# A change to a kernel

A Trainium2 kernel in raw Bass. Each change is traced through the code before it is run; then its result is given, and at the end why.

## The inputs

From the reference program:

~~~python
kernel_name = 'mk_perceiver_d1_seqx_r4_670a15'
~~~

The reference program's inputs, by name, type and shape:

~~~text
x: float32 [4, 256, 256]
ctx_1024: float32 [4, 4096, 256]
L0_xattn_w1_w: float32 [256, 256]
L0_xattn_w1_b: float32 [256]
L0_xattn_w2_w: float32 [256, 512]
L0_xattn_w2_b: float32 [256]
L0_attn_q_w: float32 [256, 256]
L0_attn_q_b: float32 [256]
L0_attn_k_w: float32 [256, 256]
L0_attn_k_b: float32 [256]
L0_attn_v_w: float32 [256, 256]
L0_attn_v_b: float32 [256]
L0_attn_o_w: float32 [256, 256]
L0_attn_o_b: float32 [256]
L0_ffn_gate_w: float32 [8, 256]
L0_ffn_wg: float32 [8, 1024, 256]
L0_ffn_wu: float32 [8, 1024, 256]
L0_ffn_wd: float32 [8, 256, 1024]
~~~

## The kernel

This version passes the check below. Parts that the changes do not touch are left out, as marked.

~~~python
import concourse.bass as bass
from concourse import mybir
from contextlib import ExitStack
F32 = mybir.dt.float32
F32R = mybir.dt.float32r
I32 = mybir.dt.int32
BF16 = mybir.dt.bfloat16
ALU = mybir.AluOpType
ACT = mybir.ActivationFunctionType
X_AXIS = mybir.AxisListType.X
P = 128
BATCH, NTOK, D = 4, 256, 256
KEYS = 4096
TOK = BATCH * NTOK
TILES = TOK // P
TPB = NTOK // P
DUOS = TILES // 2
DC = D // P
KT = KEYS // P
BANK = 512
TPG = BANK // P
CHUNKS = KEYS // BANK
PIECES = KEYS // BANK
PAIR = 2
PAIRS = KT // PAIR
HEADS, DH, WIN = 16, 16, 64
HPC = P // DH
SEEN = [P, P + WIN]
KEY0 = [0, P - WIN]
UNITS = [(t, hc) for t in range(2) for hc in range(DC)]
QUAD = 32
QUADS = P // QUAD
SIDES = 2
GROUPS = [SIDES * (t + 1) for t, _ in UNITS]
WORK = [(b, u) for b in range(BATCH) for u in range(len(UNITS))]
LOOK = 3
GROUP0 = [sum(GROUPS[v] for _, v in WORK[:n]) for n in range(len(WORK) + 1)]
E, INNER, TOPK = 8, 1024, 2
IC = INNER // P
MAT = D * INNER // P
NMAT = 3
MATGROUPS = MAT // BANK
SLOT_TILES = (TOK * TOPK + E * (P - 1)) // P
SLOTS = SLOT_TILES * P
SPARE = P // 2
# ... lines 46 to 51 stand in the diff
AHEAD = 4
EPS = 1e-5
LOWEST = -3.0e38
MASKED = -1.0e30
FIRST = 1
EPB = E // BATCH
PPB = EPB * NMAT
STEPS = MAT // BANK
KPI = 2
IPK = IC // KPI
def perceiver(nc, x, ctx, w1_w, w1_b, w2_w, w2_b, q_w, q_b, k_w, k_b, v_w, v_b, o_w, o_b,
              gate_w, wg, wu, wd, out):
    stack = ExitStack()
    with stack:
        def sb(name, cols, dt=F32):
            return stack.enter_context(nc.sbuf_tensor(name, [P, cols], dt))
        def sem(name):
            return stack.enter_context(nc.semaphore(name))
        up_dram = nc.dram_tensor("turned_up", [E, D, 2 * INNER], F32).ap()
        down_dram = nc.dram_tensor("turned_down", [E, P, MAT], F32).ap()
        x3_dram = nc.dram_tensor("normed_rows", [TOK + SPARE, D], F32).ap()
        y_dram = nc.dram_tensor("results_by_token", [RESULTS + P, D], F32).ap()
        region_a = sb("region_a", 2 * KT * D)
        region_s = sb("region_s", TPB * KEYS)
        region_w = sb("region_w", 4 * MAT)
        def cut(region, widths):
            at, parts = 0, []
            for w in widths:
                parts.append(region[:, at:at + w])
                at += w
            assert at <= region.shape[1], (at, region.shape)
            return parts
# ... lines 84 to 86 left out
        w_nat, w_turn = [w_nat0, w_nat1], [w_turn0, w_turn1]
        xn_f, xnT_f, w1T_f, w1_nat, w2_nat, q_nat, k_nat, v_nat, o_nat = cut(
            region_s, [TILES * D, DC * TOK, DC * D, DC * D, DC * 2 * D, DC * D, DC * D, DC * D, DC * D])
# ... lines 90 to 103 stand in the diff
        w_down = [region_a[:, (4 + n) * MAT:(5 + n) * MAT] for n in range(2)]
        x3n_f, x3nT_f, place_row_f, place_tile_f = cut(region_s, [TILES * D, DC * TOK, PICKS * P, PICKS * 2 * SLOT_TILES])
        x3n = x3n_f.rearrange("p (t d) -> p t d", t=TILES)
# ... lines 107 to 115 left out
        xr = xr_t[:, :].rearrange("p (t d) -> p t d", t=TILES)
        bfT_t = sb("bfT", DC * TOK)
        bfT = bfT_t[:, :].rearrange("p (c n) -> p c n", c=DC)
# ... lines 119 to 129 left out
        qwT = sb("qwT", DC * D)[:, :].rearrange("p (c n) -> p c n", c=DC)
        kwT = sb("kwT", DC * D)[:, :].rearrange("p (c n) -> p c n", c=DC)
        vwT = sb("vwT", DC * D)[:, :].rearrange("p (c n) -> p c n", c=DC)
# ... lines 133 to 135 left out
        zeros = sb("zeros", D + 1)[:, :]
        row_numbers, spare_row, way_base = sb("row_numbers", P), sb("spare_row", 1), sb("way_base", PICKS)
        mask = [sb(f"mask{t}", SEEN[t]) for t in range(TPB)]
        ident_b = sb("ident_bf16", P, BF16)
        mask_b = [sb(f"mask{t}_bf16", SIDES * SEEN[t], BF16) for t in range(TPB)]
        head_rows = sb("head_rows", HPC)
        side = sb("side_rows", SIDES)
        earlier = sb("earlier", P)
        ones = sb("ones", P)
        b1c = sb("b1_cols", DC)
# ... lines 146 to 152 stand in the diff
        mv = sb("ln_mean_var", TILES * 2)[:, :].rearrange("p (t s) -> p t s", t=TILES)
        sd = sb("ln_sd", TILES)
        rstd = sb("ln_rstd", TILES)
        cmax = sb("chunk_max", TPB * CHUNKS)[:, :].rearrange("p (t c) -> p t c", t=TPB)
        nmax = sb("neg_max", TPB)
# ... lines 158 to 167 stand in the diff
        above = above_f.rearrange("p (t e f) -> p t e f", t=TILES, e=E)
        ties = ties_f.rearrange("p (t e f) -> p t e f", t=TILES, e=E)
        lower_i = sb("lower_i", E * E)[:, :].rearrange("p (e f) -> p e f", e=E)
# ... lines 171 to 184 left out
        before = sb("chosen_before", TILES * E)[:, :].rearrange("p (t e) -> p t e", t=TILES)
# ... lines 186 to 189 left out
        first = sb("first_tile", E)
# ... lines 191 to 195 left out
        bank = [psum[:, n * BANK:(n + 1) * BANK] for n in range(8)]
# ... lines 197 to 200 left out
        w1_loaded, w2_loaded, small_loaded, biases_loaded = sem("w1_loaded"), sem("w2_loaded"), sem("small_loaded"), sem("biases_loaded")
# ... lines 202 to 204 left out
        w_stored = [sem(f"w_stored{n}") for n in range(2)]
        dve_step = sem("dve_step")
        var_ready, sd_ready, xn_ready = sem("var_ready"), sem("sd_ready"), sem("xn_ready")
# ... lines 208 to 212 left out
        scores_done, scores_out = sem("scores_done"), sem("scores_out")
        max_ready, exp_done = sem("max_ready"), sem("exp_done")
        probs_turned, probsT_high, probsT_ready = sem("probs_turned"), sem("probsT_high"), sem("probsT_ready")
        pv_done = sem("pv_done")
# ... lines 217 to 225 stand in the diff
        heads_ready = sem("heads_ready")
        p2c_done = sem("p2c_done")
# ... lines 228 to 249 left out
        def seen_scores(u):
            t = UNITS[u][0]
            return psum[:, 0:QUADS * BANK].rearrange("p (j n) -> p j n", j=QUADS)[:, :, 0:SIDES * SEEN[t]].rearrange(
                "p j (a k) -> p j a k", a=SIDES)
# ... lines 254 to 259 stand in the diff
            return cols.rearrange("p (h a) -> p h a", a=1).broadcast_to([P, HPC, SEEN[UNITS[u][0]]])
        small = [(w1_nat.rearrange("p (c n) -> p c n", c=DC), w1_w.rearrange("(c p) n -> p c n", p=P)),
                 (w2_nat.rearrange("p (c n) -> p c n", c=DC), w2_w.rearrange("(c p) n -> p c n", p=P)),
                 (q_nat.rearrange("p (c n) -> p c n", c=DC), q_w.rearrange("(c p) n -> p c n", p=P)),
# ... lines 264 to 274 stand in the diff
        def _(sp):
            for s in range(DUOS):
                sp.dma_start(xr[:, 2 * s:2 * s + 2, :], x.rearrange("b (t p) d -> p (b t) d", p=P)[:, 2 * s:2 * s + 2, :]).then_inc(x_loaded[s], 16)
# ... lines 278 to 282 left out
            def load_ctx(b, n, quarters):
                src = ctx[b].rearrange("(p t) d -> p t d", p=P)
# ... lines 285 to 370 left out
        def _(pool):
# ... lines 372 to 409 left out
            nc.gpsimd.affine_select(out=head_rows[:, :], in_=head_rows[:, :], compare_op=ALU.is_ge, fill=0.0, base=DH - 1,
                                    pattern=[[DH, HPC]], channel_multiplier=-1).then_inc(consts, 1)
            pool.wait_ge(consts, N_CONST)
            nc.gpsimd.tensor_copy(ident_b[:, :], ident[:, :]).then_inc(masks_ready, 1)
            for t in range(TPB):
                nc.gpsimd.tensor_copy(mask_b[t][:, :].rearrange("p (a k) -> p a k", a=SIDES),
                                      mask[t][:, :].rearrange("p (a k) -> p a k", a=1).broadcast_to([P, SIDES, SEEN[t]])).then_inc(masks_ready, 1)
# ... lines 417 to 427 stand in the diff
                        for q in range(4):
                            pool.wait_ge(ctx_loaded[n][q], (b // 2) * 16 + 16)
                    elif g >= 4:
                        pool.wait_ge(pv_done, b * PAIRS + g - 3 + FIRST)
# ... lines 432 to 438 left out
                    nc.gpsimd.tensor_tensor(val_lo[:, g % 4], ctx_sb[n][:, g * PAIR:(g + 1) * PAIR, :], val_hi[:, g % 4].bitcast(F32),
                                            ALU.subtract).then_inc(val_ready, 1)
# ... lines 441 to 454 stand in the diff
                    pool.wait_ge(xgT_ready, j - AHEAD + 1)
                pool.indirect_dma_start(
                    out=xg[n], out_offset=None,
                    in_=x3_dram, in_offset=bass.IndirectOffsetOnAxis(ap=token[:, j:j + 1], axis=0)).then_inc(xg_loaded[n], 16)
# ... lines 459 to 478 left out
        def _(act):
            def deviation(k, s):
                two = slice(2 * s, 2 * s + 2)
                act.wait_ge(var_ready, k * DUOS + s + 1)
                nc.scalar.activation(sd[:, two], mv[:, two, 1], ACT.Sqrt, bias=eps_c[:, :]).then_inc(sd_ready, 1)
            def turned_norm(k, dst, banks, done, at, out):
                deviation(k, 0)
                for s in range(DUOS):
                    if s + 1 < DUOS:
                        deviation(k, s + 1)
                    act.wait_ge(done, at + s)
                    copy(dst[:, :, 2 * s * P:(2 * s + 2) * P], bank[banks[s]].rearrange("p (c n) -> p c n", c=DC)).then_inc(out, 1)
            def copy(dst, src):
                return nc.scalar.activation(dst, src, ACT.Copy)
# ... lines 493 to 501 left out
            for s in range(4):
                act.wait_ge(setup_done, 8 + s)
                kc, half = s // 2, s % 2
                nc.scalar.activation(bfT[:, kc, half * BANK:(half + 1) * BANK], bank[(2, 7, 0, 1)[s]], ACT.Identity,
                                     bias=b1c[:, kc:kc + 1], scale=float(D) ** -0.5).then_inc(setup_act, 1)
            for s, dst in enumerate((qwT, kwT, vwT, owT)):
# ... lines 508 to 513 stand in the diff
                    def ctx_out(ch):
                        for c in range(DC):
                            act.wait_ge(ctx_turned, b * (CHUNKS * DC) + (ch * DC + c + 1))
                            if c == 0 and ch < 2:
                                act.wait_ge(pv_done, b * PAIRS + FIRST)
# ... lines 519 to 521 left out
                    def probs(k, t):
                        if k == 0:
                            act.wait_ge(max_ready, b * TPB + t + 1)
                        part = scores[t][:, k * (KEYS // PIECES):(k + 1) * (KEYS // PIECES)]
                        nc.scalar.activation(part, part, ACT.Exp, bias=nmax[:, t:t + 1],
                                             accum_out=lpart[:, t, k:k + 1]).then_inc(exp_done, 1)
                    def values_high(g):
                        if g < 4:
                            act.wait_ge(scores_done, b * (TPB * CHUNKS) + TPB * CHUNKS + FIRST)
                        else:
                            act.wait_ge(pv_done, b * PAIRS + g - 3 + FIRST)
# ... lines 533 to 538 stand in the diff
                    probs(1, 0)
                    for g in range(PAIRS):
                        act.wait_ge(probs_turned, b * PAIRS + g + 1 + FIRST)
                        act.wait_ge(pv_done, b * PAIRS + max(g - 1, 0) + FIRST)
                        copy(pT_hi[:, g % 2], probs_bank(g).rearrange("p (k n) -> p k n", k=PAIR)).then_inc(probsT_high, 1)
                        k = g // 2 + 1
                        if g % 2 == 0 and k < PIECES:
                            probs(k, 1)
                        elif g % 2 == 1 and k + 1 < PIECES:
# ... lines 548 to 565 stand in the diff
                nc.scalar.activation(seen_local(u), seen_local(u), ACT.Exp, scale=float(DH) ** -0.5).then_inc(local_exp, 1)
            def local_evict(n):
                b, u = WORK[n]
                for g in range(GROUPS[u]):
                    at = GROUP0[n] + g
                    act.wait_ge(local_turned, at + 1)
                    copy(pT[:, at % 4], bank[4 + at % 2].rearrange("p (k n) -> p k n", k=TPG)).then_inc(localT_ready, 1)
            def local_out(n):
# ... lines 574 to 587 stand in the diff
            nc.scalar.activation(act_pause[:, :], zeros[:, 0:1], ACT.Silu)
            def group_of(n, g):
                return w_up[n].rearrange("p (c m n) -> p m c n", m=2, c=DC)[:, g // 2, :, g % 2 * BANK:(g % 2 + 1) * BANK]
            def high(n, g):
                copy(w_hi[:, g % 3], group_of(n, g)).then_inc(high_ready, 1)
# ... lines 593 to 619 left out
        def _(dve):
            step = [0]
            def then(ins):
                step[0] += 1
                ins.then_inc(dve_step, 1)
                dve.wait_ge(dve_step, step[0])
            def statistics(k, s):
                two = range(2 * s, 2 * s + 2)
                for t in two:
                    last = nc.vector.bn_stats(bn[:, t, :], xr[:, t, :])
                then(last)
                for t in two:
                    last = nc.vector.bn_aggr(mv[:, t, :], bn[:, t, :])
                last.then_inc(var_ready, 1)
            def normalise(k, s, dst):
                two = slice(2 * s, 2 * s + 2)
                dve.wait_ge(sd_ready, k * DUOS + s + 1)
                then(nc.vector.reciprocal(rstd[:, two], sd[:, two]))
# ... lines 638 to 643 stand in the diff
                    statistics(k, s)
                    if s > 0:
                        normalise(k, s - 1, dst)
                normalise(k, DUOS - 1, dst)
            layer_norm(0, xn, lambda s: dve.wait_ge(x_loaded[s], 16))
            for s in range(4):
                dve.wait_ge(setup_done, 12 + s)
                part = xr[:, 2 * s:2 * s + 2, :]
                then(nc.vector.tensor_tensor(part, part, bank[3 + s].rearrange("p (t d) -> p t d", t=2), ALU.add))
                if s == 0:
# ... lines 654 to 667 stand in the diff
                            nc.vector.tensor_tensor(ctxT_lo[:, ch % 2, c, :], bank[4 * (ch % 2) + c], ctxT_hi[:, ch % 2, c, :].bitcast(F32),
                                                    ALU.subtract).then_inc(ctxT_ready, 1)
# ... lines 670 to 678 left out
                    def turn_weights(s):
                        k, part = s // STEPS, s % STEPS
                        at = b * PPB + k
# ... lines 682 to 684 left out
                        if k % NMAT < 2:
                            rows = w_nat[k % 2].rearrange("p (q b r) -> p b q r", b=STEPS * 2, r=QUAD)[:, 2 * part:2 * part + 2]
                            turned = w_turn[k % 2].rearrange("p (b q r) -> p b q r", b=STEPS * 2, r=QUAD)[:, 2 * part:2 * part + 2]
                        else:
                            rows = w_nat[k % 2].rearrange("p (c q j r) -> p q j c r", c=DC, q=STEPS, r=QUAD)[:, part]
                            turned = w_turn[k % 2].rearrange("p (q j c r) -> p q j c r", c=DC, q=STEPS, r=QUAD)[:, part]
                        nc.vector.transpose(turned, rows).then_inc(w_turned, 1)
                    for ch in range(CHUNKS):
                        if ch + 1 < CHUNKS:
                            ctx_low(b, ch + 1)
                        for t in range(TPB):
                            dve.wait_ge(scores_done, b * (CHUNKS * TPB) + (ch * TPB + t + 1) + FIRST)
                            nc.vector.tensor_scalar(scores[t][:, ch * BANK:(ch + 1) * BANK], bank[2 + t], 1.0, LOWEST, ALU.mult, ALU.max,
                                                    accum_out=cmax[:, t, ch:ch + 1]).then_inc(scores_out, 1)
                            if ch == CHUNKS - 1:
                                dve.wait_ge(scores_out, b * (CHUNKS * TPB) + ch * TPB + t + 1 + FIRST)
                                nc.vector.tensor_reduce(nmax[:, t:t + 1], cmax[:, t, :], axis=X_AXIS, op=ALU.max, negate=True).then_inc(max_ready, 1)
                        if ch + 1 < CHUNKS:
# ... lines 703 to 789 stand in the diff
                then(nc.vector.tensor_tensor(part, part, bank[s].rearrange("p (t d) -> p t d", t=2), ALU.add))
            layer_norm(2, x3n, output)
# ... lines 792 to 904 left out
        def _(pe):
            def turn(dst, src):
                return nc.tensor.transpose(dst, src, ident[0:src.shape[0], 0:src.shape[0]])
            def turn_two(k, s, src, dst):
                pe.wait_ge(xn_ready, k * TILES + 2 * s + 2)
                for c in range(DC):
                    for t in range(2):
                        last = turn(dst[:, (c * 2 + t) * P:(c * 2 + t + 1) * P], src[:, 2 * s + t, c * P:(c + 1) * P])
                return last
# ... lines 914 to 929 left out
            for s in range(4):
                kc, half = s // 2, s % 2
# ... lines 932 to 943 left out
            for s, nat in enumerate((q_nat, k_nat, v_nat, o_nat)):
                if s >= 2:
                    pe.wait_ge(setup_dve, s - 1)
# ... lines 947 to 952 stand in the diff
                    def turn_ctx(b, ch):
                        if ch % 2 == 0:
                            pe.wait_ge(ctx_loaded[b % 2][ch // 2], (b // 2) * 16 + 16)
# ... lines 956 to 975 left out
                        turn_ctx(0, 1)
                    for ch in range(CHUNKS):
# ... lines 978 to 983 stand in the diff
                            pe.wait_ge(exp_done, b * (TPB * PIECES) + (g // 2 + 1) * TPB)
                        if g >= 4:
                            pe.wait_ge(probsT_ready, b * PAIRS + g - 3 + FIRST)
                        for k in range(PAIR):
                            for t in range(TPB):
                                at = k * NTOK + t * P
                                last = turn(probs_bank(g)[:, at:at + P], scores[t][:, (g * PAIR + k) * P:(g * PAIR + k + 1) * P])
                        last.then_inc(probs_turned, 1)
                    def weigh(g):
                        pe.wait_ge(val_ready, b * PAIRS + g + 1)
# ... lines 994 to 999 stand in the diff
                                    last = nc.tensor.matmul(bank[6 + c][:, 0:NTOK], v[:, g % 4, k, c * P:(c + 1) * P], p[:, g % 2, k, :],
                                                            start=g == 0 and k == 0 and m == 0,
                                                            stop=g == PAIRS - 1 and k == PAIR - 1 and m == 2)
# ... lines 1003 to 1053 stand in the diff
            def local_turn(n, g):
                b, u = WORK[n]
                at = GROUP0[n] + g
                if at > 1:
                    pe.wait_ge(localT_ready, at - 1)
                for k, h, kt in blocks(u, g):
                    last = turn(bank[4 + at % 2][:, k * P:(k + 1) * P], local[u][:, h, kt * P:(kt + 1) * P])
                last.then_inc(local_turned, 1)
# ... lines 1062 to 1106 stand in the diff
                    for c in range(DC):
                        last = nc.tensor.matmul(bank[s][:, t * D:(t + 1) * D], headsT[:, c, (2 * s + t) * P:(2 * s + t + 1) * P],
                                                owT[:, c, :], start=c == 0, stop=c == DC - 1)
# ... lines 1110 to 1210 left out
~~~

## The check

Each version is built for the chip and then run in the instruction-level simulator with its race detector on. The run must end, and the outputs must be finite and agree with the reference within bounds. A version can fail by a data race, a semaphore race, a deadlock, NaN or inf, wrong values, a read of memory that it has not written, or a refusal by the build. The simulator fills memory that was never written with NaN and refuses most reads of bytes that still belong to an earlier tile.

## Change 1, to the kernel above

~~~diff
--- before.py
+++ after.py
@@ -46,6 +46,10 @@
 PICKS = TOPK * TILES
 RESULTS = TOK * TOPK
 WARM = 8
+KEPT = TPB * HEADS * QUAD
+FILLS = ["q", "k", "v"]
+LAST_ROOT, LAST_NORM, LAST_TURN = 1, 3, 5
+FILL_AT = {1: (2, 0), 2: (2, 1), 3: (2, 2), 6: (3, 0), 7: (3, 1), 8: (3, 2)}
 HIGH_ACT = [1, 5, 9, 13]
 LATE = 7
 EARLY = [1, 3]
@@ -90,14 +94,12 @@
         xn = xn_f.rearrange("p (t d) -> p t d", t=TILES)
         xnT = xnT_f.rearrange("p (c n) -> p c n", c=DC)
         w1T = w1T_f.rearrange("p (c n) -> p c n", c=DC)
-        qT_f, k_side_f, x2nT_f, sl0, sl1, sl2, sl3 = cut(region_a, [DC * TOK, SIDES * DC * TOK, DC * TOK] + [HPC * P] * 2 + [HPC * NTOK] * 2)
-        qT, x2nT = [r.rearrange("p (c n) -> p c n", c=DC) for r in (qT_f, x2nT_f)]
+        qT_f, k_side_f, v_wide_f, sl0, sl1, sl2, sl3 = cut(region_a, [DC * TOK, SIDES * DC * TOK, TILES * HEADS * QUAD] + [HPC * P] * 2 + [HPC * NTOK] * 2)
+        qT = qT_f.rearrange("p (c n) -> p c n", c=DC)
         k_side = k_side_f.rearrange("p (a c n) -> p a c n", a=SIDES, c=DC)
         local = [s.rearrange("p (h k) -> p h k", h=HPC) for s in (sl0, sl1, sl2, sl3)]
-        x2n_f, pT_f, _, headsT_f = cut(region_s, [TILES * D, 4 * BANK, DC * TOK, DC * TOK])
+        _, pT_f, _, headsT_f = cut(region_s, [TILES * D, 4 * BANK, DC * TOK, DC * TOK])
         pT = pT_f.rearrange("p (r k n) -> p r k n", r=4, k=TPG)
-        x2n = x2n_f.rearrange("p (t d) -> p t d", t=TILES)
-        v_wide_f, = cut(region_w, [TILES * HEADS * QUAD])
         v_wide = v_wide_f.rearrange("p (t h n) -> p t h n", t=TILES, h=HEADS)
         headsT = headsT_f.rearrange("p (c n) -> p c n", c=DC)
         w_up = [region_a[:, n * 2 * MAT:(n + 1) * 2 * MAT] for n in range(2)]
@@ -146,7 +148,7 @@
         qbc = sb("qb_cols", DC)
         kbc = sb("kb_cols", DC)
         b2r = sb("b2_rows", D)
-        vbr = sb("vb_rows", D)
+        vbc = sb("vb_cols", DC)
         obr = sb("ob_rows", D)
         eps_c = sb("eps", 1)
         bn = sb("ln_stats", TILES * 6)[:, :].rearrange("p (t s) -> p t s", t=TILES)
@@ -158,10 +160,13 @@
         lpart = sb("piece_sums", TPB * PIECES)[:, :].rearrange("p (t c) -> p t c", t=TPB)
         lsum = sb("sums", TPB)
         linv = sb("inv_sums", TPB)
-        oT = sb("cross_outT", DC * NTOK)[:, :].rearrange("p (c n) -> p c n", c=DC)
+        oT_t = sb("cross_outT", DC * NTOK)[:, :]
+        oT = oT_t.rearrange("p (c n) -> p c n", c=DC)
+        x2n = oT_t.rearrange("p (t d) -> p t d", t=TPB)
+        x2nT = bfT
         hmax, hsum, hinv = [sb(name, len(UNITS) * HPC)[:, :].rearrange("p (u h) -> p u h", u=len(UNITS))
                             for name in ("head_max", "head_sum", "head_inv")]
-        pause, kb_even = sb("pause", 1), sb("kb_even", DC)
+        pause, kb_side = sb("pause", 1), [sb(f"kb_side{a}", DC) for a in range(SIDES)]
         act_pause, pool_pause = sb("act_pause", 1), sb("pool_pause", PAIRS)
         lo = sb("logits", TILES * E)[:, :].rearrange("p (t e) -> p t e", t=TILES)
         above_f, ties_f, cmp23_f = cut(region_w[:, 4 * MAT - 2048:4 * MAT], [TILES * E * E] * 2 + [SLOT_TILES * (E - 1)])
@@ -217,9 +222,10 @@
         w_turned = sem("w_turned")
         oT_ready = sem("oT_ready")
         fused_done, x1_ready = sem("fused_done"), sem("x1_ready")
-        p2_done, proj_done, p2_act, p2_dve = sem("p2_done"), sem("proj_done"), sem("p2_act"), sem("p2_dve")
+        proj_done, proj_out = sem("proj_done"), sem("proj_out")
+        rstd_ready, x2_turned, x2T_ready, biased = sem("rstd_ready"), sem("x2_turned"), sem("x2T_ready"), sem("biased")
         zeroed = sem("zeroed")
-        masks_ready, sides_ready, k_odd = sem("masks_ready"), sem("sides_ready"), sem("k_odd")
+        masks_ready, sides_ready = sem("masks_ready"), sem("sides_ready")
         local_done, row_max, less_max, local_exp = sem("local_done"), sem("row_max"), sem("less_max"), sem("local_exp")
         row_sum, inv_ready, normed = sem("row_sum"), sem("inv_ready"), sem("normed")
         local_turned, localT_ready, localpv_done = sem("local_turned"), sem("localT_ready"), sem("localpv_done")
@@ -254,6 +260,10 @@
         def seen_local(u):
             t = UNITS[u][0]
             return local[u][:, :, KEY0[t]:KEY0[t] + SEEN[t]]
+        def values_of(b, a):
+            return v_wide[:, b * TPB:(b + 1) * TPB, a::SIDES, a * DH:(a + 1) * DH]
+        def values_from(part, a):
+            return part.rearrange("p (t h d) -> p t h d", t=TPB, d=DH)[:, :, a::SIDES, :]
         def by_quad(part):
             return part.rearrange("p (j a) k -> p j a k", a=SIDES)
         def over_keys(cols, u):
@@ -264,11 +274,10 @@
                  (k_nat.rearrange("p (c n) -> p c n", c=DC), k_w.rearrange("(c p) n -> p c n", p=P)),
                  (v_nat.rearrange("p (c n) -> p c n", c=DC), v_w.rearrange("(c p) n -> p c n", p=P)),
                  (o_nat.rearrange("p (c n) -> p c n", c=DC), o_w.rearrange("(c p) n -> p c n", p=P))]
-        biases = [(vbr[:, :], v_b.rearrange("(a n) -> a n", a=1).broadcast_to([P, D])),
-                  (obr[:, :], o_b.rearrange("(a n) -> a n", a=1).broadcast_to([P, D]))]
+        biases = [(obr[:, :], o_b.rearrange("(a n) -> a n", a=1).broadcast_to([P, D]))]
         for c in range(DC):
             biases.append((gwT[:, c, :], gate_w[:, c * P:(c + 1) * P].rearrange("e p -> p e")))
-        biases += [(cols[:, :], b.rearrange("(c p) -> p c", p=P)) for cols, b in ((qbc, q_b), (kbc, k_b))]
+        biases += [(cols[:, :], b.rearrange("(c p) -> p c", p=P)) for cols, b in ((qbc, q_b), (kbc, k_b), (vbc, v_b))]
         N_CONST = 14
         block = stack.enter_context(nc.Block())
         @block.sync
@@ -417,11 +426,27 @@
             def queries_high_part(i):
                 for m in range(2):
                     nc.gpsimd.tensor_copy(bf_hi[:, m], bfT[:, :, (2 * i + m) * NTOK:(2 * i + m + 1) * NTOK]).then_inc(queries_high, 1)
+            def rows_normed(b):
+                pool.wait_ge(rstd_ready, b + 1)
+                for t in range(TPB):
+                    at = b * TPB + t
+                    nc.gpsimd.tensor_scalar(x2n[:, t, :], xr[:, at, :], mv[:, at, 0:1], rstd[:, at:at + 1],
+                                            ALU.subtract, ALU.mult).then_inc(xn_ready, 1)
+                if b == 0:
+                    pool.wait_ge(biases_loaded, 16 * len(biases))
+                part = xr[:, b * TPB:(b + 1) * TPB, :]
+                pool.wait_ge(xn_ready, TILES + (b + 1) * TPB)
+                nc.gpsimd.tensor_tensor(part, part, obr[:, :].rearrange("p (a d) -> p a d", a=1).broadcast_to([P, TPB, D]),
+                                        ALU.add).then_inc(biased, 1)
             pool.wait_ge(setup_act, 11)
             queries_high_part(0)
             for b in range(BATCH):
                 n = b % 2
                 highs = PAIRS - len(HIGH_ACT)
+                if b > 0:
+                    rows_normed(b - 1)
+                if b == BATCH - 1:
+                    nc.gpsimd.memset(v_wide_f[:, 0:2 * KEPT], 0.0).then_inc(zeroed, 1)
                 for g in range(PAIRS):
                     if g == 0:
                         pool.wait_ge(scores_done, b * (TPB * CHUNKS) + TPB * CHUNKS + FIRST)
@@ -441,14 +466,14 @@
                     if n == 1 and b + 1 < BATCH and g == LATE:
                         queries_high_part((b + 1) // 2)
             pool.wait_ge(pv_done, BATCH * PAIRS + FIRST)
-            for n in range(2):
-                pool.wait_ge(w_stored[n], 16 * QUADS * E * NMAT // 2 + FIRST)
-            nc.gpsimd.memset(v_wide_f, 0.0).then_inc(zeroed, 1)
             for hc in range(DC):
                 nc.gpsimd.memset(local[DC + hc][:, :, 0:KEY0[1]], 0.0).then_inc(zeroed, 1)
+            nc.gpsimd.memset(v_wide_f[:, 2 * KEPT:], 0.0).then_inc(zeroed, 1)
             for n, (b, u) in enumerate(WORK):
                 pool.wait_ge(inv_ready, n + 1)
                 nc.gpsimd.tensor_tensor(seen_local(u), seen_local(u), over_keys(hinv[:, u, :], u), ALU.mult).then_inc(normed, 1)
+                if n == LAST_NORM:
+                    rows_normed(BATCH - 1)
             def gather_rows(j):
                 n = j % AHEAD
                 if j >= AHEAD:
@@ -508,6 +533,9 @@
                 act.wait_ge(setup_done, 16 + s)
                 copy(dst, bank[(2, 7, 3, 4)[s]].rearrange("p (c n) -> p c n", c=DC)).then_inc(setup_act, 1)
             nc.scalar.activation(act_pause[:, :], zeros[:, 0:1], ACT.Exp)
+            def rows_turned(b):
+                act.wait_ge(x2_turned, b + 1)
+                copy(x2nT[:, :, b * NTOK:(b + 1) * NTOK], bank[7].rearrange("p (c n) -> p c n", c=DC)).then_inc(x2T_ready, 1)
             for i in range(BATCH // 2):
                 for n in range(2):
                     b = i * 2 + n
@@ -533,6 +561,11 @@
                         copy(val_hi[:, g % 4], ctx_sb[n][:, g * PAIR:(g + 1) * PAIR, :]).then_inc(val_high_act, 1)
                     for ch in range(CHUNKS):
                         ctx_out(ch)
+                        if b > 0 and ch == 3:
+                            deviation(1, b - 1)
+                            nc.scalar.activation(act_pause[:, :], zeros[:, 0:1], ACT.Exp)
+                    if b > 0:
+                        rows_turned(b - 1)
                     probs(0, 0)
                     values_high(HIGH_ACT[0])
                     probs(0, 1)
@@ -548,18 +581,22 @@
                             probs(k + 1, 0)
                         if g + 1 in HIGH_ACT and g > 0:
                             values_high(g + 1)
-            turned_norm(1, x2nT, range(DUOS), p2_done, 1, p2_act)
-            act.wait_ge(biases_loaded, 16 * len(biases))
-            act.wait_ge(sides_ready, 1 + DC)
-            for s in range(4 * DC):
-                act.wait_ge(proj_done, s + 1)
-                half, c = s // (2 * DC), s % DC
-                cols = slice(half * BANK, (half + 1) * BANK)
-                if s // DC % 2 == 0:
-                    nc.scalar.activation(qT[:, c, cols], bank[(4 + s) % 8], ACT.Identity, bias=qbc[:, c:c + 1]).then_inc(p2_act, 1)
-                else:
-                    nc.scalar.activation(k_side[:, 0, c, cols], bank[(4 + s) % 8], ACT.Identity, bias=kb_even[:, c:c + 1],
-                                         scale=side[:, 0:1]).then_inc(p2_act, 1)
+            def project_out(b, f):
+                act.wait_ge(proj_done, b * len(FILLS) + f + 1)
+                cols = slice(b * NTOK, (b + 1) * NTOK)
+                for c in range(DC):
+                    part = bank[7][:, c * NTOK:(c + 1) * NTOK]
+                    if f == 0:
+                        last = nc.scalar.activation(qT[:, c, cols], part, ACT.Identity, bias=qbc[:, c:c + 1])
+                    elif f == 1:
+                        for a in range(SIDES):
+                            last = nc.scalar.activation(k_side[:, a, c, cols], part, ACT.Identity, bias=kb_side[a][:, c:c + 1],
+                                                        scale=side[:, a:a + 1])
+                    else:
+                        if c == 0:
+                            act.wait_ge(zeroed, 1 if b < 2 else 2 + DC)
+                        last = copy(values_of(b, c), values_from(bank[7], c))
+                last.then_inc(proj_out, 1)
             def local_softmax(n):
                 b, u = WORK[n]
                 act.wait_ge(less_max, n + 1)
@@ -574,14 +611,26 @@
                 b, u = WORK[n]
                 t, hc = UNITS[u]
                 act.wait_ge(localpv_done, n + 1)
-                copy(headsT[:, hc, b * NTOK + t * P:b * NTOK + (t + 1) * P], bank[6 + n % 2][:, 0:P]).then_inc(heads_ready, 1)
-            for n in range(LOOK):
-                local_softmax(n)
+                nc.scalar.activation(headsT[:, hc, b * NTOK + t * P:b * NTOK + (t + 1) * P], bank[6][:, 0:P], ACT.Identity,
+                                     bias=vbc[:, hc:hc + 1]).then_inc(heads_ready, 1)
+            local_softmax(0)
+            project_out(1, 0)
+            local_softmax(1)
+            project_out(1, 1)
+            project_out(1, 2)
+            local_softmax(2)
             for n in range(len(WORK)):
                 local_evict(n)
                 local_out(n)
                 if n + LOOK < len(WORK):
                     local_softmax(n + LOOK)
+                if n == LAST_ROOT:
+                    deviation(1, BATCH - 1)
+                    nc.scalar.activation(act_pause[:, :], zeros[:, 0:1], ACT.Exp)
+                if n == LAST_TURN:
+                    rows_turned(BATCH - 1)
+                if n in FILL_AT:
+                    project_out(*FILL_AT[n])
             turned_norm(2, x3nT, range(DUOS), p3_done, 1, p3_act)
             act.wait_ge(lm_ready, 1)
             nc.scalar.activation(ex, ex, ACT.Exp).then_inc(gate_exp, 1)
@@ -638,6 +687,10 @@
                 for t in range(2 * s, 2 * s + 2):
                     nc.vector.tensor_scalar(dst[:, t, :], xr[:, t, :], mv[:, t, 0:1], rstd[:, t:t + 1],
                                             ALU.subtract, ALU.mult).then_inc(xn_ready, 1)
+            def root_inverse(s):
+                two = slice(2 * s, 2 * s + 2)
+                dve.wait_ge(sd_ready, DUOS + s + 1)
+                nc.vector.reciprocal(rstd[:, two], sd[:, two]).then_inc(rstd_ready, 1)
             def layer_norm(k, dst, before):
                 for s in range(DUOS):
                     before(s)
@@ -654,14 +707,49 @@
                     dve.wait_ge(b2_loaded, 16)
                 nc.vector.tensor_tensor(part, part, b2r[:, :].rearrange("p (a d) -> p a d", a=1).broadcast_to([P, 2, D]),
                                         ALU.add).then_inc(setup_dve, 1)
-            step_at = step[0]
-            PER = 2
+            def key_sides():
+                dve.wait_ge(biases_loaded, 16 * len(biases))
+                then(nc.vector.tensor_reduce(side[:, :], head_rows[:, :].rearrange("p (j a) -> p a j", a=SIDES), axis=X_AXIS, op=ALU.add))
+                for a in range(SIDES):
+                    for c in range(DC):
+                        nc.vector.tensor_tensor(kb_side[a][:, c:c + 1], kbc[:, c:c + 1], side[:, a:a + 1], ALU.mult).then_inc(sides_ready, 1)
+                dve.wait_ge(sides_ready, SIDES * DC)
+            def first_queries():
+                dve.wait_ge(proj_done, 1)
+                for c in range(DC):
+                    last = nc.vector.tensor_scalar(qT[:, c, 0:NTOK], bank[2][:, c * NTOK:(c + 1) * NTOK], qbc[:, c:c + 1], None, ALU.add)
+                last.then_inc(proj_out, 1)
+            def first_keys():
+                dve.wait_ge(proj_done, 2)
+                for a in range(SIDES):
+                    for c in range(DC):
+                        last = nc.vector.tensor_scalar(k_side[:, a, c, 0:NTOK], bank[3][:, c * NTOK:(c + 1) * NTOK], kbc[:, c:c + 1], side[:, a:a + 1],
+                                                       ALU.add, ALU.mult)
+                last.then_inc(proj_out, 1)
+            def first_values():
+                dve.wait_ge(proj_done, 3)
+                dve.wait_ge(zeroed, 1)
+                for a in range(SIDES):
+                    last = nc.vector.tensor_copy(values_of(0, a), values_from(bank[2], a))
+                last.then_inc(proj_out, 1)
+            def local_max(n):
+                b, u = WORK[n]
+                dve.wait_ge(local_done, n + 1)
+                nc.vector.tensor_reduce(hmax[:, u, :], seen_scores(u), axis=X_AXIS, op=ALU.max).then_inc(row_max, 1)
+                if n >= len(UNITS):
+                    dve.wait_ge(local_turned, GROUP0[n - len(UNITS) + 1])
+                dve.wait_ge(row_max, n + 1)
+                nc.vector.tensor_tensor(by_quad(seen_local(u)), seen_scores(u), by_quad(over_keys(hmax[:, u, :], u)),
+                                        ALU.subtract).then_inc(less_max, 1)
+            def local_sum(n):
+                b, u = WORK[n]
+                dve.wait_ge(local_exp, n + 1)
+                nc.vector.tensor_reduce(hsum[:, u, :], seen_local(u), axis=X_AXIS, op=ALU.add).then_inc(row_sum, 1)
+                dve.wait_ge(row_sum, n + 1)
+                nc.vector.reciprocal(hinv[:, u, :], hsum[:, u, :]).then_inc(inv_ready, 1)
             for i in range(BATCH // 2):
                 for n in range(2):
                     b = i * 2 + n
-                    def then_b(ins, k):
-                        ins.then_inc(dve_step, 1)
-                        dve.wait_ge(dve_step, b * PER + (step_at + k))
                     def ctx_low(b, ch):
                         for c in range(DC):
                             dve.wait_ge(ctxT_high, b * (CHUNKS * DC) + (ch * DC + c + 1))
@@ -703,87 +791,57 @@
                             turn_weights(ch + sum(e < ch for e in EARLY))
                         if ch in EARLY:
                             turn_weights(ch + EARLY.index(ch) + 1)
+                        if b > 0 and ch == 2:
+                            root_inverse(b - 1)
                     def probs_low(g):
                         dve.wait_ge(probsT_high, b * PAIRS + g + 1)
                         nc.vector.tensor_tensor(pT_lo[:, g % 2], probs_bank(g).rearrange("p (k n) -> p k n", k=PAIR), pT_hi[:, g % 2].bitcast(F32),
                                                 ALU.subtract).then_inc(probsT_ready, 1)
                     early = CHUNKS - 1 + len(EARLY)
+                    if b == BATCH - 1:
+                        first_queries()
                     for g in range(PAIRS):
                         probs_low(g)
+                        if b == 1 and g == 2:
+                            key_sides()
+                        if b == BATCH - 1 and g == 0:
+                            first_keys()
+                        if b == BATCH - 1 and g == 2:
+                            first_values()
                         if early + g < PPB * STEPS:
                             turn_weights(early + g)
                         if n == 1 and b + 1 < BATCH and g == LATE + 2:
                             queries_low((b + 1) // 2)
                     dve.wait_ge(exp_done, b * (TPB * PIECES) + TPB * PIECES)
-                    then_b(nc.vector.tensor_reduce(lsum[:, :], lpart, axis=X_AXIS, op=ALU.add), 1)
-                    then_b(nc.vector.reciprocal(linv[:, :], lsum[:, :]), 2)
+                    then(nc.vector.tensor_reduce(lsum[:, :], lpart, axis=X_AXIS, op=ALU.add))
+                    then(nc.vector.reciprocal(linv[:, :], lsum[:, :]))
                     dve.wait_ge(pv_done, b * PAIRS + PAIRS + FIRST)
                     for c in range(DC):
                         last = nc.vector.tensor_copy(oT[:, c, :], bank[6 + c][:, 0:NTOK])
                     last.then_inc(oT_ready, 1)
                     if b + 1 < BATCH:
                         ctx_low(b + 1, 0)
+                    else:
+                        local_max(0)
                     dve.wait_ge(fused_done, b + 1)
                     for t in range(TPB):
                         part = xr[:, b * TPB + t, :]
                         last = nc.vector.scalar_tensor_tensor(out=part, in0=bank[6][:, t * D:(t + 1) * D], scalar=linv[:, t:t + 1], in1=part,
                                                               op0=ALU.mult, op1=ALU.add)
                     last.then_inc(x1_ready, 1)
-            step[0] += BATCH * PER
-            dve.wait_ge(x1_ready, BATCH + FIRST)
-            dve.wait_ge(probs_turned, BATCH * PAIRS + FIRST)
-            layer_norm(1, x2n, lambda s: None)
-            dve.wait_ge(xn_ready, 2 * TILES)
-            dve.wait_ge(biases_loaded, 16 * len(biases))
-            then(nc.vector.tensor_tensor(xr, xr, obr[:, :].rearrange("p (a d) -> p a d", a=1).broadcast_to([P, TILES, D]), ALU.add))
-            then(nc.vector.tensor_reduce(side[:, :], head_rows[:, :].rearrange("p (j a) -> p a j", a=SIDES), axis=X_AXIS, op=ALU.add))
-            nc.vector.tensor_copy(pause[:, :], zeros[:, 0:1]).then_inc(sides_ready, 1)
-            for c in range(DC):
-                nc.vector.tensor_tensor(kb_even[:, c:c + 1], kbc[:, c:c + 1], side[:, 0:1], ALU.mult).then_inc(sides_ready, 1)
-            def odd_keys(s):
-                half, c = s // (2 * DC), s % DC
-                dve.wait_ge(p2_act, 4 + s + 1)
-                nc.vector.tensor_scalar(k_side[:, 1, c, half * BANK:(half + 1) * BANK], bank[(4 + s) % 8], kbc[:, c:c + 1], side[:, 1:2],
-                                        ALU.add, ALU.mult).then_inc(k_odd, 1)
-            for s in (2, 3, 6, 7):
-                odd_keys(s)
-            def local_max(n):
-                b, u = WORK[n]
-                dve.wait_ge(local_done, n + 1)
-                nc.vector.tensor_reduce(hmax[:, u, :], seen_scores(u), axis=X_AXIS, op=ALU.max).then_inc(row_max, 1)
-                if n >= len(UNITS):
-                    dve.wait_ge(local_turned, GROUP0[n - len(UNITS) + 1])
-                dve.wait_ge(row_max, n + 1)
-                nc.vector.tensor_tensor(by_quad(seen_local(u)), seen_scores(u), by_quad(over_keys(hmax[:, u, :], u)),
-                                        ALU.subtract).then_inc(less_max, 1)
-            def local_sum(n):
-                b, u = WORK[n]
-                dve.wait_ge(local_exp, n + 1)
-                nc.vector.tensor_reduce(hsum[:, u, :], seen_local(u), axis=X_AXIS, op=ALU.add).then_inc(row_sum, 1)
-                dve.wait_ge(row_sum, n + 1)
-                nc.vector.reciprocal(hinv[:, u, :], hsum[:, u, :]).then_inc(inv_ready, 1)
-            def values(s):
-                dve.wait_ge(proj_done, 4 * DC + s + 1)
-                src = bank[(4 + 4 * DC + s) % 8].rearrange("p (t h d) -> p t h d", t=2, d=DH)
-                add = vbr[:, :].rearrange("p (a h d) -> p a h d", a=1, d=DH).broadcast_to([P, 2, HEADS, DH])
-                for a in range(SIDES):
-                    last = nc.vector.tensor_tensor(v_wide[:, 2 * s:2 * s + 2, a::SIDES, a * DH:(a + 1) * DH],
-                                                   src[:, :, a::SIDES, :], add[:, :, a::SIDES, :], ALU.add)
-                last.then_inc(p2_dve, 1)
-            dve.wait_ge(zeroed, 1 + DC)
-            local_max(0)
-            values(0)
-            values(1)
+                    dve.wait_ge(x1_ready, b + 1 + FIRST)
+                    statistics(1, b)
             local_max(1)
             local_sum(0)
-            values(2)
-            values(3)
             local_max(2)
             for n in range(len(WORK)):
                 if n + 1 < len(WORK):
                     local_sum(n + 1)
                 if n + LOOK < len(WORK):
                     local_max(n + LOOK)
+                if n == LAST_ROOT + 1:
+                    root_inverse(BATCH - 1)
+            dve.wait_ge(biased, BATCH)
             def output(s):
                 dve.wait_ge(p2c_done, s + 1)
                 part = xr[:, 2 * s:2 * s + 2, :]
@@ -947,6 +1005,36 @@
                 turn_weight(nat, D, 0, (2, 7, 3, 4)[s]).then_inc(setup_done, 1)
             pe.wait_ge(setup_act, 15)
             pe.wait_ge(setup_dve, 4)
+            def rows_turn(b):
+                pe.wait_ge(xn_ready, TILES + (b + 1) * TPB)
+                for c in range(DC):
+                    for t in range(TPB):
+                        last = turn(bank[7][:, (c * TPB + t) * P:(c * TPB + t + 1) * P], x2n[:, t, c * P:(c + 1) * P])
+                last.then_inc(x2_turned, 1)
+            def project(b, f, out):
+                cols = slice(b * NTOK, (b + 1) * NTOK)
+                for h in range(2):
+                    for c in range(DC):
+                        if f < 2:
+                            rows, w = (qwT, kwT)[f][:, c, h * P:(h + 1) * P], x2nT[:, c, cols]
+                        else:
+                            rows, w = x2nT[:, c, b * NTOK + h * P:b * NTOK + (h + 1) * P], vwT[:, c, :]
+                        last = nc.tensor.matmul(out[:, h * NTOK:(h + 1) * NTOK], rows, w, start=c == 0, stop=c == DC - 1)
+                last.then_inc(proj_done, 1)
+            def local_score(n):
+                b, u = WORK[n]
+                t, hc = UNITS[u]
+                if n > 0:
+                    pe.wait_ge(less_max, n)
+                wide = SIDES * SEEN[t]
+                for j in range(QUADS):
+                    nc.tensor.matmul(bank[j][:, 0:wide], ident_b[:, :], mask_b[t][:, :], start=True, stop=False)
+                first = b * NTOK + KEY0[t]
+                for j in range(QUADS):
+                    quad = slice(j * QUAD, (j + 1) * QUAD)
+                    last = nc.tensor.matmul(bank[j][:, 0:wide], qT[quad, hc, b * NTOK + t * P:b * NTOK + (t + 1) * P],
+                                            k_side[quad, :, hc, first:first + SEEN[t]], start=False, stop=True)
+                last.then_inc(local_done, 1)
             for i in range(BATCH // 2):
                 for n in range(2):
                     b = i * 2 + n
@@ -978,6 +1066,8 @@
                         pe.wait_ge(ctxT_ready, b * (CHUNKS * DC) + (ch + 1) * DC)
                         if ch + 2 < CHUNKS:
                             turn_ctx(b, ch + 2)
+                        if b > 0 and ch == CHUNKS - 2:
+                            rows_turn(b - 1)
                         score(ch)
                     def turn_probs(g):
                         if g % 2 == 0:
@@ -994,6 +1084,8 @@
                         pe.wait_ge(probsT_ready, b * PAIRS + g + 1 + FIRST)
                         if g == 0:
                             pe.wait_ge(x1_ready, b + FIRST)
+                            if b > 0:
+                                pe.wait_ge(x2T_ready, b)
                         for k in range(PAIR):
                             for c in range(DC):
                                 for m, (v, p) in enumerate(((val_lo, pT_hi), (val_hi, pT_lo), (val_hi, pT_hi))):
@@ -1003,51 +1095,33 @@
                             if k == 0 and g + 2 < PAIRS:
                                 turn_probs(g + 2)
                         last.then_inc(pv_done, 1)
+                    if b == BATCH - 1:
+                        pe.wait_ge(x2T_ready, 1)
+                        pe.wait_ge(scores_out, (b + 1) * (TPB * CHUNKS) - 1 + FIRST)
+                        project(0, 0, bank[2])
                     turn_probs(0)
                     turn_probs(1)
+                    if b == BATCH - 1:
+                        pe.wait_ge(scores_out, (b + 1) * (TPB * CHUNKS) + FIRST)
+                        project(0, 1, bank[3])
                     for g in range(PAIRS):
                         weigh(g)
+                        if b == BATCH - 1 and g == 0:
+                            pe.wait_ge(proj_out, 1)
+                            project(0, 2, bank[2])
                     if b + 1 < BATCH:
                         turn_ctx(b + 1, 0)
                         turn_ctx(b + 1, 1)
+                    else:
+                        pe.wait_ge(masks_ready, 1 + TPB)
+                        pe.wait_ge(proj_out, len(FILLS))
+                        local_score(0)
                     pe.wait_ge(oT_ready, b + 1)
                     for t in range(TPB):
                         for c in range(DC):
                             last = nc.tensor.matmul(bank[6][:, t * D:(t + 1) * D], oT[:, c, t * P:(t + 1) * P], w2T[:, DC + c, :],
                                                     start=c == 0, stop=c == DC - 1)
                     last.then_inc(fused_done, 1)
-            pe.wait_ge(x1_ready, BATCH + FIRST)
-            def project(s):
-                half, w, hc = s // (2 * DC), (qwT, kwT)[s // DC % 2], s % DC
-                if s >= 4:
-                    pe.wait_ge(p2_act, s - 3)
-                for c in range(DC):
-                    last = nc.tensor.matmul(bank[(4 + s) % 8], w[:, c, hc * P:(hc + 1) * P], x2nT[:, c, half * BANK:(half + 1) * BANK],
-                                            start=c == 0, stop=c == DC - 1)
-                last.then_inc(proj_done, 1)
-            for s in range(DUOS):
-                turn_two(1, s, x2n, bank[s]).then_inc(p2_done, 1)
-                if s >= 1:
-                    pe.wait_ge(p2_act, 2)
-                    project(s - 1)
-            pe.wait_ge(p2_act, 4)
-            for s in range(DUOS - 1, 4 * DC):
-                project(s)
-            pe.wait_ge(p2_act, 4 + 4 * DC)
-            def local_score(n):
-                b, u = WORK[n]
-                t, hc = UNITS[u]
-                if n > 0:
-                    pe.wait_ge(less_max, n)
-                wide = SIDES * SEEN[t]
-                for j in range(QUADS):
-                    nc.tensor.matmul(bank[j][:, 0:wide], ident_b[:, :], mask_b[t][:, :], start=True, stop=False)
-                first = b * NTOK + KEY0[t]
-                for j in range(QUADS):
-                    quad = slice(j * QUAD, (j + 1) * QUAD)
-                    last = nc.tensor.matmul(bank[j][:, 0:wide], qT[quad, hc, b * NTOK + t * P:b * NTOK + (t + 1) * P],
-                                            k_side[quad, :, hc, first:first + SEEN[t]], start=False, stop=True)
-                last.then_inc(local_done, 1)
             def blocks(u, g):
                 kt, a = g // SIDES, g % SIDES
                 return [(k, SIDES * k + a, kt) for k in range(TPG)]
@@ -1062,45 +1136,44 @@
             def local_weigh(n):
                 b, u = WORK[n]
                 t, hc = UNITS[u]
-                if n > 1:
-                    pe.wait_ge(heads_ready, n - 1)
+                if n > 0:
+                    pe.wait_ge(heads_ready, n)
+                else:
+                    pe.wait_ge(x1_ready, BATCH + FIRST)
                 for g in range(GROUPS[u]):
                     at = GROUP0[n] + g
                     pe.wait_ge(localT_ready, at + 1)
                     for k, h, kt in blocks(u, g):
-                        last = nc.tensor.matmul(bank[6 + n % 2][k * QUAD:(k + 1) * QUAD, 0:P], v_wide[:, b * TPB + kt, hc * HPC + h, :],
+                        last = nc.tensor.matmul(bank[6][k * QUAD:(k + 1) * QUAD, 0:P], v_wide[:, b * TPB + kt, hc * HPC + h, :],
                                                 pT[:, at % 4, k, :], start=g == 0, stop=g == GROUPS[u] - 1)
                     if g + 2 < GROUPS[u]:
                         local_turn(n, g + 2)
                 last.then_inc(localpv_done, 1)
-            def value_rows(s):
-                at = 4 + 4 * DC + s
-                pe.wait_ge(p2_act, at - 7)
-                if s >= 2:
-                    pe.wait_ge(k_odd, s - 1)
-                for t in range(2):
-                    for c in range(DC):
-                        last = nc.tensor.matmul(bank[at % 8][:, t * D:(t + 1) * D], x2nT[:, c, (2 * s + t) * P:(2 * s + t + 1) * P],
-                                                vwT[:, c, :], start=c == 0, stop=c == DC - 1)
-                last.then_inc(proj_done, 1)
-            pe.wait_ge(k_odd, 4)
-            pe.wait_ge(masks_ready, 1 + TPB)
-            local_score(0)
-            value_rows(0)
-            value_rows(1)
+            def project_next(b, f):
+                pe.wait_ge(x2T_ready, b + 1)
+                if (b, f) != (1, 0):
+                    pe.wait_ge(proj_out, b * len(FILLS) + f)
+                project(b, f, bank[7])
+            project_next(1, 0)
             local_score(1)
-            value_rows(2)
-            value_rows(3)
+            project_next(1, 1)
+            project_next(1, 2)
             local_score(2)
-            pe.wait_ge(p2_dve, 4)
-            pe.wait_ge(zeroed, 1 + DC)
+            pe.wait_ge(zeroed, 2 + DC)
             for n in range(len(WORK)):
                 pe.wait_ge(normed, n + 1)
                 local_turn(n, 0)
                 local_turn(n, 1)
                 if n + LOOK < len(WORK):
+                    if WORK[n + LOOK][1] == 0:
+                        pe.wait_ge(proj_out, WORK[n + LOOK][0] * len(FILLS) + 2)
                     local_score(n + LOOK)
                 local_weigh(n)
+                if n == LAST_TURN:
+                    pe.wait_ge(proj_out, (BATCH - 1) * len(FILLS))
+                    rows_turn(BATCH - 1)
+                if n in FILL_AT:
+                    project_next(*FILL_AT[n])
             pe.wait_ge(heads_ready, len(WORK))
             for s in range(4):
                 for t in range(2):
~~~

### Trace

**Step 1. Hunks in order.**
- Constants: KEPT = 2·16·32 = 1024, FILL_AT, LAST_ROOT, LAST_NORM, LAST_TURN.
- `region_a`: v_wide enters, x2nT leaves. `region_s` drops x2n, and `region_w` drops v_wide.
- `vbr` becomes `vbc`. x2n aliases `oT_t`, x2nT aliases bfT, and kb_side becomes two tiles.
- Semaphores: p2_* and k_odd go; proj_out, rstd_ready, x2_turned, x2T_ready and biased come.
- `biases` keeps six entries.
- Pool: `rows_normed`, memsets split, w_stored wait removed.
- ACT: rows_turned, project_out, v bias in local_out.
- DVE: key_sides, first_*, root_inverse, per-batch statistics, `then_b` replaced by `then`.
- PE: rows_turn, project, local_score(0) moved into b=3, fills on bank 7, local_weigh on bank 6 only.

**Step 2. Space and old contents of `region_a`.** The widths are 2048+4096+4096+2·1024+2·2048 = 16384 = 2·KT·D, an exact fit. The context pair appears to split it at 8192. qT is 0..2047, k_side 2048..6143, v_wide 6144..10239. The early memset `[0:2*KEPT]` ends at 8192, so batch 3's half is untouched. Is batch 2's half idle by then? Pool first waits for `rstd_ready` 3, which DVE raises after `sd_ready` 7, which ACT raises after its own batch 2 reads. PE's batch 2 work precedes the fused result that DVE read for `statistics(1, 2)`. The upper memset and `local[2]`, `local[3]` follow `pv_done` of the whole loop.

**Step 3. The x2n/oT alias.** For batch b, DVE writes oT and PE reads it before `fused_done`. DVE then computes statistics. Only after root_inverse, in batch b+1, does Pool write x2n. PE turns x2n at ch=6, before any weigh, and DVE rewrites oT after `pv_done`. The alias is ordered both ways. For b=3 the same chain runs through DVE n=2 and Pool n=3.

**Step 4. The x2nT/bfT alias.** Rows of batch 0 overwrite columns 0..255 in b=1, after all scores of b=1. Are queries still wanted there? High and low parts are taken two batches at a time: batches 0 and 1 at the start, 2 and 3 during b=1. Batch 2's columns are first overwritten in b=3. No live query is lost.

**Step 5. Statistics chain in b=1.** `var_ready` reaches 5 at the end of b=0. ACT runs deviation after ctx_out(3); its context turn is issued at PE ch=1 and needs only ctx_low(1). DVE waits at ch=2 for `sd_ready` 5, having already supplied ctx_low(3). Pool raises `xn_ready` to 10, and PE waits for 8+2 = 10. `xn_ready` ends at 16, matching the third norm's waits from 18. DVE waits for `biased` 4 first, so Pool and DVE increments do not mix.

**Step 6. Banks in b=3.** The `g >= 4` wait in turn_probs implies four probability banks. Contexts use 0, 1, 4, 5, scores 2, 3 and weigh 6, 7; the definition of `probs_bank` is left out.
- Bank 2: project(0,0) waits for `scores_out` one short of complete; t=0 is read by then.
- Bank 3: the next waits for the full count.
- Bank 2 again: project(0,2) waits for `proj_out` 1.
- Banks 0..3: local_score(0) waits for `proj_out` 3, and weigh(15) already waited for the last probability eviction.
- Bank 7: rows_turn follows `oT_ready` of the preceding batch; weigh(0) waits for `x2T_ready`.

The PSUM rule in the Trainium skill is one engine at a time per bank and quadrant; each handover has a semaphore.

**Step 7. Can first_* deadlock?** first_queries needs project(0,0), which needs scores DVE has finished. first_keys follows probs_low(0) and needs project(0,1), issued before weigh(0). first_values follows probs_low(2), turned inside weigh(0), and project(0,2) comes right after. Its `zeroed` 1 comes from Pool at the start of b=3. No cycle.

**Step 8. The local loop.** `proj_out` is 3 from DVE, then 4, 5, 6 from batch 1.
- n=1: score(4) waits for 5. project_next(2,0) waits for 6.
- n=5: score(8) waits for 8, raised by (2,1) at n=2. rows_turn waits for 9, raised at n=3, and `xn_ready` 16, from Pool n=3.
- n=9: score(12) waits for 11, raised at n=7.
- weigh(12) needs value projection 12: `heads_ready` 12 is raised by ACT after project_out(3,2) at n=8.

DVE root_inverse(3) at n=2 needs ACT n=1, whose softmax(4) needs local_max(4) at DVE n=1. This settles. Bank 6: `heads_ready` n before weigh(n), and `x1_ready` for n=0.

**Step 9. Arithmetic.** Normalised weights sum to 1, so adding v_b after weighting is equivalent. Quad k holds heads 2k and 2k+1 in 16-row halves, so partition p matches feature hc·128+p of `vbc`. Key scale and bias give side·(x+kb). project starts h=1 only after h=0 has stopped, so clearing bank bits does no harm. v_wide is zeroed before each value write: ACT waits for 1 or 4 = 2+DC. Pool touches only SBUF.

**Step 10. Removed waits.** ACT no longer waits for biases; project_out(1,0) waits for `proj_done` 4, which PE issues after `proj_out` 3, which DVE raised after key_sides had waited for them. head_rows reaches DVE through queries_high. Where the biases are loaded is left out; key_sides and Pool now need them in b=1.

Pool's `w_stored` wait is gone. It guarded v_wide in `region_w`, which moved. Does it guard anything else? `above_f` sits in the last 2048 columns of `region_w` and DVE writes it at gating. If that is w_turn1, the last store's read needs an order, formerly given through `zeroed`. The split at lines 84 to 86, and DVE lines 792 to 904, are left out, so this stays open. The new v_wide also lies under w_up[1] and w_down[0]; their load waits are left out too.

**Step 11. Weighing.** Every printed handover closes. The riskiest new access is the early v_wide memset beside live context, closed by `pool.wait_ge(rstd_ready, b + 1)` and the 2·KEPT bound. The open residue is a data race on `region_w` or on weight prefetch, resting on unseen lines. A pass is the likelier forecast.

Verdict before the run: it passes the check (chance of passing: 68 in 100).

### Result

The version failed with a data race.

~~~text
RaceCondition: Single-core race (core 0)
WRITE(region_w) without proper synchronization with prior op READ(region_w) that updates w_stored1 to 721, but this WRITE only waited on w_stored1 >= 705. The prior op is SDMA packets on HWDGE queue of SP (qSPDynamicHW) engines 0,1,2,3,4,5,6,7,8,9,10,11,12,13,14,15 (#175 on engine 0).
Prior Instruction I-255 :  SP DMACopy wait:S[w_turned]>=96 out=[dt.float32@turned_down_set+1835008:[[2048, 32], [65536, 4], [1, 512]]] in=[dt.float32@region_w_set+6144:[[8192, 32], [512, 4], [1, 512]]] queue=qSPDynamicHW mode=Copy oob_is_err=True cce_op=AluOpType.bypass single_packet=False ant_dge_precooked=True  update:S[w_stored1]+=16
Current Instruction I-3611 : DVE TensorTensor out=[dt.float32@region_w_set+6144:[[8192, 128], [1, 512]]] in=[dt.float32@logits_set:[[64, 128], [8, 8], [0, 8], [1, 8]], dt.float32@logits_set:[[64, 128], [1, 64], [0, 8]]] op=AluOpType.is_gt 
~~~

## Trying a fix

Step 10 left this open: DVE's `above_f` write at `region_w` column 6144 has only `w_stored1` 705 behind it, while SP's store signals 721. The deleted Pool wait ordered it. Restoring that wait before the `zeroed` memsets covers both stores and every engine downstream.

~~~diff
--- before.py
+++ after.py
@@ -467,4 +467,6 @@
                         queries_high_part((b + 1) // 2)
             pool.wait_ge(pv_done, BATCH * PAIRS + FIRST)
+            for n in range(2):
+                pool.wait_ge(w_stored[n], 16 * QUADS * E * NMAT // 2 + FIRST)
             for hc in range(DC):
                 nc.gpsimd.memset(local[DC + hc][:, :, 0:KEY0[1]], 0.0).then_inc(zeroed, 1)
~~~

Pool then waits for 769 on both store semaphores before raising the later `zeroed` counts and the last `biased`. DVE waits for `biased` 4 before `output`, so gating follows every store; ACT and PE inherit the order through `zeroed` 4. The early memset stays ahead, so `first_values` is not blocked. The stores likely need nothing from Pool after this point. The remaining risk is a weight load over the moved `v_wide`, whose waits are left out. Chance of passing: 82 in 100.

The patched version passed the check.

The run confirms that the restored Pool wait closes the race, and the check finds no second fault; the patched version was not run on a chip. It orders more than needed: Pool's later memsets and `normed` work write only `region_a`, yet now wait for the last store. A wait on DVE beside `dve.wait_ge(biased, BATCH)` would likely suit too; other tenants of `region_w` may stand on left-out lines. "every engine downstream" is too wide: ACT, PE and DVE are shown, SP's waits are left out.

## Why change 1 failed

The deciding rule, from the Trainium skill's DMA page, is that only the full completion count says a transfer has finished. Before the change DVE inherited that count through `dve.wait_ge(zeroed, 1 + DC)`; now its `zeroed` 1 is raised earlier. The detector found no other order here, so on a chip an overtaken store would put gating data into the stored weights. Much local work lies between, so a real overlap may be rare.

The trace in hindsight. Step 10 asked the right question: "If that is w_turn1, the last store's read needs an order, formerly given through `zeroed`." It then answered "this stays open", and step 11 forecast a pass.

Printed code carried it further. `region_w` is exactly `4 * MAT`, which fits two `w_nat` and two `w_turn` buffers of one matrix each (their split is left out, but the reported store reads from column 6144), and `above_f` takes the first 512 of its last MAT columns. DVE's `turn_weights` likely needs, before rewriting a turned buffer, only the previous matrix in that same buffer stored; its wait is left out. The one printed wait for all 12 matrices of each buffer was Pool's, and both it and DVE's `zeroed, 1 + DC` are deleted. No added line on DVE replaces them; in the failing version `biased` and `rstd_ready` say nothing of stores. A deleted wait for a final count, with scratch still in that region, called for a lower chance of passing than 68. Step 11 instead named the early `v_wide` memset as the riskiest new access, which it was not.

The other residue, weight prefetch over `v_wide`, is not reported, and the patched version passes. Step 4 also has a false step: "after all scores of b=1" does not hold. PE issues `rows_turn(b - 1)` before `score(ch)` at ch=6, and `rows_turned` waits only for `x2_turned`, so ACT may overwrite columns 0..255 before the last scores of b=1. What likely keeps the alias safe is the step's other reason, that the high and low parts of those queries are taken beforehand.

To carry over. When a buffer moves out of a shared region and its guard is deleted, list every later tenant of the old region and find, for each, an order, direct or through another engine's wait, after the last earlier access to its bytes; where that access is a DMA, a wait for less than its full completion count is no such order. A wait made by another engine may have covered them through a second semaphore.
